# A change to a kernel

A Trainium2 kernel in raw Bass. Each change is traced through the code before it is run; then its result is given, and at the end why.

## The inputs

The reference program's inputs, by name, type and shape:

~~~text
x: float32 [128, 64, 128]
ctx_1024: float32 [128, 64, 128]
_lenS2: int32 [128]
mask_BxS_bf1: bool [128, 64]
L0_attn_WQ: float32 [128, 128]
L0_attn_bQ: float32 [128]
L0_attn_WK: float32 [128, 128]
L0_attn_bK: float32 [128]
L0_attn_WV: float32 [128, 128]
L0_attn_bV: float32 [128]
L0_attn_WO: float32 [8, 128]
L0_attn_bO: float32 [128]
L0_xattn_Wq: float32 [128, 128]
L0_xattn_bq: float32 [128]
L0_xattn_Wk: float32 [128, 128]
L0_xattn_bk: float32 [128]
L0_xattn_Wv: float32 [128, 128]
L0_xattn_bv: float32 [128]
L0_xattn_Wo: float32 [128, 128]
L0_xattn_bo: float32 [128]
L0_ffn_w1: float32 [512, 128]
L0_ffn_conv_w: float32 [512, 1, 3]
L0_ffn_conv_b: float32 [512]
L0_ffn_w2: float32 [128, 512]
L1_attn_Wq: float32 [128, 128]
L1_attn_bq: float32 [128]
L1_attn_Wk: float32 [128, 128]
L1_attn_bk: float32 [128]
L1_attn_Wv: float32 [128, 128]
L1_attn_bv: float32 [128]
L1_attn_Wo: float32 [128, 128]
L1_attn_bo: float32 [128]
L1_attn_gamma: float32 [128]
L1_attn_beta: float32 [128]
L1_xattn_Wq: float32 [128, 128]
L1_xattn_bq: float32 [128]
L1_xattn_Wk: float32 [128, 128]
L1_xattn_bk: float32 [128]
L1_xattn_Wv: float32 [128, 128]
L1_xattn_bv: float32 [128]
L1_xattn_Wf: float32 [128, 128]
L1_xattn_bf: float32 [128]
L1_ffn_router_w: float32 [8, 128]
L1_ffn_gate_proj: float32 [8, 128, 352]
L1_ffn_up_proj: float32 [8, 128, 352]
L1_ffn_down_proj: float32 [8, 352, 128]
L2_attn_ln1_w: float32 [4, 128]
L2_attn_tm_mix_k: float32 [4, 1, 1, 128]
L2_attn_tm_mix_v: float32 [4, 1, 1, 128]
L2_attn_tm_mix_r: float32 [4, 1, 1, 128]
L2_attn_tm_k_w: float32 [4, 128, 128]
L2_attn_tm_v_w: float32 [4, 128, 128]
L2_attn_tm_r_w: float32 [4, 128, 128]
L2_attn_tm_o_w: float32 [4, 128, 128]
L2_attn_time_decay: float32 [4, 128]
L2_attn_time_first: float32 [4, 128]
L2_attn_ln2_w: float32 [4, 128]
L2_attn_cm_mix_k: float32 [4, 1, 1, 128]
L2_attn_cm_mix_r: float32 [4, 1, 1, 128]
L2_attn_cm_k_w: float32 [4, 512, 128]
L2_attn_cm_v_w: float32 [4, 128, 512]
L2_attn_cm_r_w: float32 [4, 128, 128]
L2_attn_lnf_w: float32 [128]
L2_xattn_W: float32 [128, 128]
L2_xattn_b: float32 [128]
L2_ffn_Wg: float32 [128, 8]
L2_ffn_bg: float32 [8]
L2_ffn_W1: float32 [8, 128, 512]
L2_ffn_b1: float32 [8, 512]
L2_ffn_W2: float32 [8, 512, 128]
L2_ffn_b2: float32 [8, 128]
L3_attn_Wq: float32 [128, 128]
L3_attn_bq: float32 [128]
L3_attn_Wk: float32 [128, 128]
L3_attn_bk: float32 [128]
L3_attn_Wv: float32 [128, 128]
L3_attn_bv: float32 [128]
L3_attn_rel_emb: float32 [16, 511]
L3_xattn_Wq1: float32 [128, 512]
L3_xattn_Wk1: float32 [128, 512]
L3_xattn_Wv1: float32 [128, 512]
L3_xattn_Wk2: float32 [128, 512]
L3_xattn_Wv2: float32 [128, 512]
L3_xattn_Wo: float32 [512, 128]
L3_xattn_bo: float32 [128]
L3_ffn_slot_query: float32 [1, 16, 128]
L3_ffn_d_Wq: float32 [128, 128]
L3_ffn_d_Wk: float32 [128, 128]
L3_ffn_d_Wv: float32 [128, 128]
L3_ffn_d_Wo: float32 [128, 128]
L3_ffn_d_bq: float32 [128]
L3_ffn_d_bk: float32 [128]
L3_ffn_d_bv: float32 [128]
L3_ffn_d_bo: float32 [128]
L3_ffn_c_Wq: float32 [128, 128]
L3_ffn_c_Wk: float32 [128, 128]
L3_ffn_c_Wv: float32 [128, 128]
L3_ffn_c_Wo: float32 [128, 128]
L3_ffn_c_bq: float32 [128]
L3_ffn_c_bk: float32 [128]
L3_ffn_c_bv: float32 [128]
L3_ffn_c_bo: float32 [128]
L3_ffn_e_ln_g: float32 [16, 128]
L3_ffn_e_ln_b: float32 [16, 128]
L3_ffn_e_W1: float32 [16, 128, 512]
L3_ffn_e_b1: float32 [16, 512]
L3_ffn_e_Wg: float32 [16, 128, 512]
L3_ffn_e_bg: float32 [16, 512]
L3_ffn_e_W2: float32 [16, 512, 128]
L3_ffn_e_b2: float32 [16, 128]
~~~

## The kernel

This version passes the check below. Parts that the changes do not touch are left out, as marked.

~~~python
from contextlib import ExitStack
import numpy as np
import concourse.bass as bass
from concourse import mybir
F32 = mybir.dt.float32
U8 = mybir.dt.uint8
I32 = mybir.dt.int32
ALU = mybir.AluOpType
ACT = mybir.ActivationFunctionType
AX = mybir.AxisListType.X
P = 128
B, S = 128, 64
# ... lines 13 to 24 left out
    def sb(self, name, shape, dt=F32):
        return self.ctx.enter_context(self.nc.sbuf_tensor(f"{self.name}_{name}", shape, dt))
# ... lines 27 to 31 left out
    def sem(self, name):
        self.semaphores.append(self.nc.alloc_semaphore(f"{self.name}_{name}"))
        return self.semaphores[-1]
# ... lines 35 to 48 left out
    def __init__(self, s, name, width, k, mean, var, eps, after=None):
        self.width, self.k, self.mean, self.var = width, k, mean, var
        self.eps = k["eps5"] if eps == 1e-5 else k["eps6"]
# ... lines 52 to 95 left out
    for _, _, step, at in sorted(steps, key=lambda s: s[:2]):
# ... lines 97 to 109 left out
def interleaved(*groups):
    order = sorted((start + (m - first) * period + place, g, j, m) for g, (first, turns, start, period, steps) in enumerate(groups)
                   for j, (place, _) in enumerate(steps) for m in range(first, first + turns))
    for _, g, j, m in order:
        groups[g][4][j][1](m)
# ... lines 115 to 142 left out
def mha(nc, k, name, cross, w, col, scale, at, out_mult=1.0, has_wo=True, add_q=False, bias=None,
        rowmask=None, centred=True, arriving=None, early=None, ahead=(), in_place=False):
    CT = 256
    NB, NT = CT // S, T // CT
    with ExitStack() as ctx:
# ... lines 148 to 151 left out
        bias_sb = s.sb("bias", [P, 16 * S]) if bias is not None else None
# ... lines 153 to 162 left out
        ps = ctx.enter_context(nc.psum_tensor(f"{name}_ps", [P, 8, BANK], F32))
# ... lines 164 to 175 left out
        PERIOD, place = at
# ... lines 177 to 205 left out
        def log_then_exp(act, dst, from_psum, first, second, t, power, eps=None):
# ... lines 207 to 517 left out
def wide_mha(nc, k, name, cross, w, col, scale, at, out_mult=1.0, has_wo=True, add_q=False, bias=None,
        rowmask=None, centred=True, arriving=None, early=None, ahead=(), by_dve=()):
    CT = 256
    NB, NT = CT // S, T // CT
    with ExitStack() as ctx:
# ... lines 523 to 526 left out
        bias_sb = s.sb("bias", [P, 16 * S]) if bias is not None else None
# ... lines 528 to 537 left out
        ps = ctx.enter_context(nc.psum_tensor(f"{name}_ps", [P, 8, BANK], F32))
# ... lines 539 to 551 left out
        PERIOD, place = at
# ... lines 553 to 572 left out
        def log_then_exp(act, dst, from_psum, first, second, t, power, eps=None):
# ... lines 574 to 578 left out
            act.activation(dst, dst, ACT.Exp, scale=power).then_inc(second, 1)
        @block.sync
        def _(sp):
            if early is None:
                for tile, part in zip(W, w):
                    sp.dma_start(tile[:], part).then_inc(loaded, 16)
# ... lines 585 to 639 left out
        def _(pe):
# ... lines 641 to 716 left out
            def variance(t):
                pe.wait_ge(sq_ready, t + 1)
                pe.matmul(ps[:, 7, CT:2 * CT], k["avg"][:], sq[t % 2][:], start=True, stop=True).then_inc(var_mm, 1)
# ... lines 720 to 746 left out
        def _(act):
# ... lines 748 to 761 left out
            def exponentials(half):
                def step(t):
                    e = E[t % 2][:, 16 * half:16 * half + 16, :]
                    act.wait_ge(sub_ready[half], t + 1)
                    act.activation(e, e, ACT.Exp).then_inc(exp_ready[half], 1)
# ... lines 767 to 772 left out
            def square(t):
# ... lines 774 to 778 left out
                if centred:
                    act.activation(sq[t % 2][:], r[t % 2][:], ACT.Square).then_inc(sq_ready, 1)
                else:
                    act.activation(sq[t % 2][:], ps[:, 7, 0:CT], ACT.Square, bias=bo[:]).then_inc(sq_ready, 1)
# ... lines 783 to 793 left out
        def _(dve):
            dve.tensor_scalar(bk[:], column("bk"), scale, None, ALU.mult).then_inc(bk_ready, 1)
# ... lines 796 to 871 left out
def quantised_ffn(nc, k, early):
    CT, NS, HT = 512, 4, 4
    NT, CLOSE_AFTER = T // CT, 5
    with ExitStack() as ctx:
# ... lines 876 to 886 left out
        ps = ctx.enter_context(nc.psum_tensor("L0_ffn_ps", [P, 8, BANK], F32))
# ... lines 888 to 927 left out
        def _(pe):
            def turn_tokens(t):
# ... lines 930 to 934 left out
                if t == 0:
                    pe.wait_ge(w_abs, 2)
                    pe.matmul(ps[:, 0, 0:2], k["avg"][:], wsum[:], start=True, stop=True).then_inc(w_total, 1)
# ... lines 938 to 995 left out
            def widen(t):
                pe.wait_ge(rs_ready, t // 4 + 1)
                pe.wait_ge(var_ready, min(t + CLOSE_AFTER, NT - 1) + 1)
                if t >= 1:
                    pe.wait_ge(closed, t)
                for j in range(NS):
                    c0 = NS * t + j
                    m = pe.matmul(ps[:, 7, j * P:(j + 1) * P], rs[:, c0:c0 + 1].to_broadcast([P, P]), ident[:],
                                  start=True, stop=True)
                m.then_inc(wide_mm, 1)
# ... lines 1006 to 1010 left out
        def _(act):
# ... lines 1012 to 1018 left out
            def quantise_tokens(t):
# ... lines 1020 to 1023 left out
                for j in range(NS):
                    m = act.activation(xq[u][:, j, :], ps[:, 6, j * P:(j + 1) * P], ACT.Identity, bias=half_round[:],
                                       scale=qs[u][:, 0, j:j + 1])
# ... lines 1027 to 1040 left out
            def silu(half):
                def step(t):
                    part = c[t % 2][:, 2 * half:2 * half + 2, :]
                    act.wait_ge(c_ready[half], t + 1)
                    act.activation(part, part, ACT.Silu).then_inc(silu_ready[half], 1)
# ... lines 1046 to 1066 left out
            def square(t):
# ... lines 1068 to 1070 left out
                act.activation(sq[t % 2][:], x_of(t), ACT.Square).then_inc(sq_ready, 1)
            def rstd(t):
                if t % 4 < 3:
                    return
                part = slice(NS * (t - 3), NS * (t + 1))
                act.wait_ge(var_ready, t + 1)
                act.preload_act_table_set("natural_log_exp_and_others")
                act.activation(rs[:, part], var[:, part], ACT.Ln, bias=k["eps5"]).then_inc(ln_ready, 1)
                act.wait_ge(ln_ready, t // 4 + 1)
                act.activation(rs[:, part], rs[:, part], ACT.Exp, scale=-0.5).then_inc(rs_ready, 1)
# ... lines 1081 to 1086 left out
        def _(dve):
            dve.memset(half_round[:], ROUND).then_inc(round_set, 1)
            def token_scales(u, j, part, src, sem, t):
                dve.tensor_reduce(amax[u][:, j, part], src, AX, ALU.max, apply_absolute_value=True).then_inc(sem, 1)
# ... lines 1091 to 1094 left out
                dve.reciprocal(qs[u][:, j, part], qinv[u][:, j, part]).then_inc(sem, 1)
# ... lines 1096 to 1173 left out
def linear_attention(nc, k, early, col):
    CT, NS = 512, 4
    NB, NT = CT // S, T // CT
    with ExitStack() as ctx:
# ... lines 1178 to 1183 left out
        kv, at = s.sbs("kv", [P, 2, NS, P]), s.sbs("at", [P, CT])
        ra, sa, h, rb, sb = (s.sbs(n, [P, CT]) for n in ("ra", "sa", "h", "rb", "sb"))
        ps = ctx.enter_context(nc.psum_tensor("L1_attn_ps", [P, 8, BANK], F32))
# ... lines 1187 to 1208 left out
        def _(pe):
# ... lines 1210 to 1265 left out
            def variance_a(t):
# ... lines 1267 to 1269 left out
                pe.matmul(ps[:, 7, :], k["avg"][:], sa[t % 2][:], start=True, stop=True).then_inc(va_mm, 1)
# ... lines 1271 to 1274 left out
            def variance_b(t):
                pe.wait_ge(sqb_ready, t + 1)
                pe.wait_ge(lna_ready, t + 1)
                pe.matmul(ps[:, 7, :], k["avg"][:], sb[t % 2][:], start=True, stop=True).then_inc(vb_mm, 1)
# ... lines 1279 to 1282 left out
        def _(act):
            act.preload_act_table_set("natural_log_exp_and_others")
            def exp_keys(t):
                u = t % 2
                act.wait_ge(k_low, t + 1)
                act.activation(low_k[u][:], low_k[u][:], ACT.Exp).then_inc(k_exp, 1)
            def exp_queries(t):
                u = t % 2
                act.wait_ge(q_low, t + 1)
                act.activation(low_q[u][:], low_q[u][:], ACT.Exp).then_inc(q_exp, 1)
            def square_keys(t):
# ... lines 1294 to 1296 left out
                act.activation(ks[t % 2][:], fk[t % 2][:], ACT.Square).then_inc(k_sq, 1)
            def key_scale(t):
                act.wait_ge(ks_mm, t + 1)
                act.activation(ks[t % 2][:], ps[:, 3, :], ACT.Ln, bias=k["eps6"]).then_inc(ks_ln, 1)
                act.wait_ge(ks_ln, t + 1)
                act.activation(ks[t % 2][:], ks[t % 2][:], ACT.Exp, scale=-0.5).then_inc(ks_ready, 1)
# ... lines 1303 to 1312 left out
            def square_a(t):
# ... lines 1314 to 1316 left out
                act.activation(sa[t % 2][:], ra[t % 2][:], ACT.Square).then_inc(sqa_ready, 1)
            def rstd_a(t):
                act.wait_ge(va_mm, t + 1)
                act.activation(sa[t % 2][:], ps[:, 7, :], ACT.Ln, bias=k["eps6"]).then_inc(lna_ready, 1)
                act.wait_ge(lna_ready, t + 1)
                act.activation(sa[t % 2][:], sa[t % 2][:], ACT.Exp, scale=-0.5).then_inc(rsa_ready, 1)
            def square_b(t):
# ... lines 1324 to 1326 left out
                act.activation(sb[t % 2][:], rb[t % 2][:], ACT.Square).then_inc(sqb_ready, 1)
            def rstd_b(t):
                act.wait_ge(vb_mm, t + 1)
                act.activation(sb[t % 2][:], ps[:, 7, :], ACT.Ln, bias=k["eps5"]).then_inc(lnb_ready, 1)
                act.wait_ge(lnb_ready, t + 1)
                act.activation(sb[t % 2][:], sb[t % 2][:], ACT.Exp, scale=-0.5).then_inc(rsb_ready, 1)
# ... lines 1333 to 1404 left out
def routed_experts(nc, k, d, name, early, ahead=()):
    gated = name == "L1_ffn"
    NE, NT, RING = 8, T // P, 8
    SLOTS = 2 * NT + NE
    TURNS = SLOTS // RING
    F = d[name + "_up"].shape[2]
    FT = -(-F // P)
    rows = [min(P, F - P * a) for a in range(FT)]
    UP = 2 * F if gated else F
    CT, NQ, QT = 4 * P, T // (4 * P), 4
    xrows = nc.dram_tensor(name + "_xrows", (T, P), F32, kind="Internal").ap()
    yrows = nc.dram_tensor(name + "_yrows", ((2 * NT + SLOTS) * P, P), F32, kind="Internal").ap()
    with ExitStack() as ctx:
        s = Scope(nc, ctx, name)
        wide = s.sb("wide", [P, P + NE])
# ... lines 1420 to 1424 left out
        iota, ticket, before, total_of, resets, dump, rank = (
            k[x] for x in ("iota", "ticket", "before", "ones", "resets", "dump", "rank"))
        lg, pr, hot1, hot2, eq, both, slot, upto = (s.sb(x, [P, NE, NT]) for x in (
            "lg", "pr", "hot1", "hot2", "eq", "both", "slot", "upto"))
        small = s.sb("small", [P, 6, NT])
# ... lines 1430 to 1449 left out
        ps = s.psum("ps")
# ... lines 1451 to 1470 left out
        def _(sp):
# ... lines 1472 to 1484 left out
            for v in range(RING):
                sp.wait_ge(scattered[v], 16 * TURNS)
# ... lines 1487 to 1511 left out
        def _(pe):
            pe.wait_ge(wide_ready, 1)
            for g, js in enumerate(parts3):
                if g >= 4:
                    pe.wait_ge(tok_ready, g - 3)
                for a, j in enumerate(js):
                    r = pe.matmul(ps[0][:, g % 4, a * (P + NE):(a + 1) * (P + NE)], xres[:, j * P:(j + 1) * P], wide[:],
# ... lines 1519 to 1533 left out
            def tokens(t):
                pe.wait_ge(gathered[t % RING], 16 * (t // RING + 1))
                pe.wait_ge(xT_ready, t + 1)
                pe.transpose(ps[0][:, 3, 0:P], xg[t % RING][:], ident[:]).then_inc(x_mm, 1)
# ... lines 1538 to 1564 left out
            staggered(SLOTS, 1, (0, tokens), (1.1, expand), (2.75, turn), (4.4, contract))
# ... lines 1566 to 1574 left out
            def variance(q):
# ... lines 1576 to 1578 left out
                pe.matmul(ps[q // 2 % 2][:, 2 + q % 2, :], k["avg"][:], sq[q % 3], start=True, stop=True) \
# ... lines 1580 to 1582 left out
        def _(act):
# ... lines 1584 to 1595 left out
            def centre(first, last):
                for n in range(first, last):
# ... lines 1598 to 1601 left out
                    act.activation(mT[0][0:height, 0:P], block, ACT.Copy, scale=-1.0 / P, accum_out=mean[0:height, j:j + 1]) \
# ... lines 1603 to 1607 left out
            act.activation(pr[:], lg[:], ACT.Exp).then_inc(exp_ready, 1)
            act.wait_ge(second_ready, 1)
            act.activation(small[:, 3:5, :], small[:, 3:5, :], ACT.Exp).then_inc(exp_ready, 1)
            act.wait_ge(hi_ready, 2)
            for g in range(GROUPS):
                if g >= 2:
                    act.wait_ge(col_ready, g - 1)
                for n in range(3):
                    j = 8 * g + 5 + n
                    act.activation(apart[:, 3 * (g % 2) + n, :], iota[:], ACT.Square, bias=neg_hi[:, j:j + 1]).then_inc(apart_ready, 1)
                if g >= 3:
                    act.wait_ge(inv_mm, g - 2)
                for n in range(3):
                    j = 8 * g + 5 + n
                    act.wait_ge(apart_ready, 3 * g + n + 1)
                    h = act.activation(col_hot[g % 3][:, 5 + n, :], apart[:, 3 * (g % 2) + n, :], ACT.Relu,
                                       bias=ticket[:, j:j + 1], scale=neg_ticket[:, j:j + 1])
# ... lines 1625 to 1649 left out
            def weigh(q):
                v = q % 4
                act.wait_ge(y_loaded[v], 32 * (q // 4 + 1))
                for a in range(2):
                    j = 4 * q + a
                    z = act.activation(ya[v][:, a, :], ya[v][:, a, :], ACT.Identity, scale=wt[:, 0, j:j + 1])
                z.then_inc(weighed, 1)
            def square(q):
                act.wait_ge(xc_mm, q + 1)
                act.activation(sq[q % 3], ps[q // 2 % 2][:, q % 2, :], ACT.Square).then_inc(sq_ready, 1)
            def rstd(q):
# ... lines 1661 to 1663 left out
                act.activation(rs[q % 3], ps[q // 2 % 2][:, 2 + q % 2, :], ACT.Ln, bias=k["eps5"]).then_inc(ln_ready, 1)
                act.wait_ge(ln_ready, q + 1)
                act.activation(rs[q % 3], rs[q % 3], ACT.Exp, scale=-0.5).then_inc(rs_ready, 1)
            staggered(NQ, 2.7, (0, weigh), (3.3, square), (6.4, rstd))
        @block.vector
        def _(dve):
            dve.sem_inc(xT_ready, 1)
            dve.sem_inc(y_ready, 1)
            dve.tensor_copy(wide[:, P:P + NE], k[name + "_router"][:])
            dve.tensor_copy(wide[:, 0:P], ident[:]).then_inc(wide_ready, 1)
# ... lines 1674 to 1687 left out
            def first_of(marked, hot):
                then(dve.tensor_reduce(small[:, 5, :], over_experts(marked), AX, ALU.max))
                dve.tensor_tensor(hot[:], rank3, by_token(small[:, 5, :]), ALU.is_equal).then_inc(hot_ready, 1)
            then(dve.memset(small[:, 3, :], 0.0))
# ... lines 1692 to 1702 left out
            then(dve.tensor_reduce(small[:, 0, :], over_experts(lg), AX, ALU.max))
            dve.tensor_tensor(lg[:], lg[:], by_token(small[:, 0, :]), ALU.subtract).then_inc(shifted, 1)
# ... lines 1705 to 1709 left out
            dve.tensor_reduce(small[:, 4, :], over_experts(slot), AX, ALU.max).then_inc(route, 1)
            steps[0] += 1
            dve.wait_ge(route, steps[0])
            then(dve.tensor_tensor(eq[:], slot[:], by_token(small[:, 4, :]), ALU.is_equal))
# ... lines 1714 to 1768 left out
            then(dve.tensor_reduce(small[:, 1, :], over_experts(pr), AX, ALU.add))
            then(dve.reciprocal(small[:, 2, :], small[:, 1, :]))
            then(dve.tensor_tensor(wt[:], small[:, 3:5, :], small[:, 2:3, :].to_broadcast([P, 2, NT]), ALU.mult))
            if gated:
                then(dve.tensor_tensor(small[:, 3, :], wt[:, 0, :], wt[:, 1, :], ALU.add))
                then(dve.reciprocal(small[:, 4, :], small[:, 3, :]))
                then(dve.tensor_tensor(wt[:], wt[:], small[:, 4:5, :].to_broadcast([P, 2, NT]), ALU.mult))
# ... lines 1776 to 1824 left out
def rwkv(nc, k, d, ahead=()):
    NL, CT = 4, 512
    NT, NB, S1, FT = T // CT, CT // S, S + 1, 4
# ... lines 1828 to 1833 stand in the diff
        now, old = s.sb("now", [P, NL * 3, P]), s.sb("old", [P, NL * 3, P])
        rnow = s.sb("rnow", [P, NL, P])
        wo, wck, wcv = s.sb("wo", [P, NL, P]), s.sb("wck", [P, NL, FT * P]), s.sb("wcv", [P, NL, FT, P])
        col = s.sb("col", [P, NL, 9])
        tnow, told, cnow, cold = (s.sb("tnow", [P, NL, 3]), s.sb("told", [P, NL, 3]), s.sb("cnow", [P, NL, 2]),
                                  s.sb("cold", [P, NL, 2]))
# ... lines 1840 to 1845 stand in the diff
        gv, dn, er, er2, mix, rmix, rmix2 = (s.sb(x, [P, CT]) for x in ("gv", "dn", "er", "er2", "mix", "rmix", "rmix2"))
        kmix, = (s.sb(x, [P, CT]) for x in ("kmix",))
        rl = s.sb("rl", [P, FT, CT])
        ps = s.psum("ps")[0]
        col_loaded, w_steps, rate_exp, ready = (s.sem(x) for x in ("col_loaded", "w_steps", "rate_exp", "ready"))
        w_loaded = [s.sem(f"w_loaded{l}") for l in range(NL)]
        sq1, var1_mm, ln1, rs1, h1, k_mm, v_mm, r_mm, rc, er_exp, er_ready, mx = (s.sem(x) for x in (
            "sq1", "var1_mm", "ln1", "rs1", "h1", "k_mm", "v_mm", "r_mm", "rc", "er_exp", "er_ready", "mx"))
        ab_arg, ab_ready, g_raw, g_arg, g_ready, bv_ready, den_ready, num_ready, gv_ready, top, low, low_r = (
            s.sem(x) for x in ("ab_arg", "ab_ready", "g_raw", "g_arg", "g_ready", "bv_ready", "den_ready", "num_ready",
                               "gv_ready", "top", "low", "low_r"))
        ln_low, rec, wkv, o_mm, xc2, sq2, var2_mm, ln2, rs2, h2, half_mix, mixed = (s.sem(x) for x in (
            "ln_low", "rec", "wkv", "o_mm", "xc2", "sq2", "var2_mm", "ln2", "rs2", "h2", "half_mix", "mixed"))
        half_kmix, kmixed = (s.sem(x) for x in ("half_kmix", "kmixed"))
        half_rmix, rmixed, half_rmix2, rmixed2 = (s.sem(x) for x in ("half_rmix", "rmixed", "half_rmix2", "rmixed2"))
# ... lines 1861 to 1866 stand in the diff
        LOADS = 6
        def at(m):
# ... lines 1869 to 1875 left out
        def tokens(t):
            return t.rearrange("p b t -> p (b t)")
        @block.sync
        def _(sp):
# ... lines 1880 to 1882 left out
            for l in range(NL):
# ... lines 1884 to 1886 left out
                    sp.dma_start(tile[:, l, :], wkvro[l, :, j, :]).then_inc(w_loaded[l], 16)
                sp.dma_start(wck[:, l, :], d["L2_attn_wck"][l]).then_inc(w_loaded[l], 16)
# ... lines 1889 to 1901 stand in the diff
            def keys(m):
                pe.wait_ge(kmixed, m + 1)
# ... lines 1904 to 1906 left out
                if m:
                    pe.wait_ge(ab_arg, m)
                    pe.wait_ge(g_raw, m)
                pe.matmul(ps[:, 2, :], now[:, 3 * at(m)[0], :], kmix[:], start=True, stop=True).then_inc(k_mm, 1)
            def values(m):
                pe.wait_ge(h1, m + 1)
# ... lines 1913 to 1916 left out
            def receptance(m):
                pe.wait_ge(rmixed, m + 1)
                if m:
                    pe.wait_ge(rc, m)
                pe.matmul(ps[:, 4, :], now[:, 3 * at(m)[0] + 2, :], rmix[:], start=True, stop=True).then_inc(r_mm, 1)
# ... lines 1922 to 1939 stand in the diff
            def receptance2(m):
                l = at(m)[0]
# ... lines 1942 to 1945 left out
            def contract(m, half):
                pe.wait_ge((sra, srb)[half], m + 1)
                if not half:
                    pe.wait_ge(rrc, m + 1)
                for a in (2 * half, 2 * half + 1):
                    r = pe.matmul(ps[:, 7, :], wcv[:, at(m)[0], a, :], rl[:, a, :], start=(a == 0), stop=(a == FT - 1))
# ... lines 1952 to 1955 left out
            def end_sum(m):
                e = m - TURNS
                bank = 2 + e % 2
                pe.wait_ge(h1, m + 1)
                if e == 0:
                    pe.wait_ge(ab_arg, TURNS)
                    pe.wait_ge(g_raw, TURNS)
                elif e == 1:
                    pe.wait_ge(bv_ready, TURNS)
                    pe.wait_ge(gv_ready, TURNS)
                else:
                    pe.wait_ge(eclosed, e - 1)
                pe.matmul(ps[:, bank, :], center[:], xres[:, e * CT:(e + 1) * CT], start=True, stop=False)
                pe.matmul(ps[:, bank, :], endw[:], hp1[:, :, 1:S1], start=False, stop=True).then_inc(er_mm, 1)
            def end_variance2(m):
                e = m - TURNS
                pe.wait_ge(esq2, e + 1)
                if e:
# ... lines 1974 to 1980 stand in the diff
                            (60.2, lambda m: hidden(m, 1)), (63.6, lambda m: contract(m, 0)),
                            (65.1, lambda m: contract(m, 1)), (70.0, centred))),
                        (TURNS, NT, END, END_PERIOD, ((-1.7, variance1), (11.9, end_sum), (14.7, end_variance2))))
        @block.scalar
        def _(act):
            act.preload_act_table_set("natural_log_exp_and_others")
            act.wait_ge(col_loaded, 32)
            act.activation(rate[:], col[:, :, 4], ACT.Exp).then_inc(rate_exp, 1)
            def square1(m):
                if m >= NT:
                    act.wait_ge(xc3, m - NT + 1)
                if m:
                    act.wait_ge(var1_mm, m)
                act.activation(sqa[:], before(m), ACT.Square).then_inc(sq1, 1)
# ... lines 1995 to 2004 stand in the diff
                if m % NT == 0:
                    act.wait_ge(ready, m // NT + 1)
                if m:
                    act.wait_ge(r_mm, m)
                act.activation(flat(rmix[:]), hp1[:, :, 1:S1], ACT.Identity, scale=tnow[:, l, 2:3]).then_inc(half_rmix, 1)
            def half_mixed_k(m):
                l = at(m)[0]
                act.wait_ge(h1, m + 1)
# ... lines 2013 to 2016 left out
                act.activation(flat(kmix[:]), hp1[:, :, 1:S1], ACT.Identity, scale=tnow[:, l, 0:1]).then_inc(half_kmix, 1)
            def exp_r(m):
                act.wait_ge(rc, m + 1)
                act.activation(er[:], er[:], ACT.Exp, scale=-1.0).then_inc(er_exp, 1)
            def ln_r(m):
                act.wait_ge(er_exp, m + 1)
                act.activation(er[:], er[:], ACT.Ln, bias=1.0).then_inc(er_ready, 1)
            def exp_ab(m):
                act.wait_ge(ab_arg, m + 1)
                e2 = ex[:, 1:3, :, :].rearrange("p j b t -> p (j b) t")[:, :, 1:S]
                act.activation(e2, e2, ACT.Exp).then_inc(ab_ready, 1)
            def exp_g(m):
                act.wait_ge(g_arg, m + 1)
                act.activation(ex[:, 0, :, 1:S], ex[:, 0, :, 1:S], ACT.Exp).then_inc(g_ready, 1)
            def ln_denominator(m):
# ... lines 2032 to 2034 left out
                act.activation(tokens(dl[:]), dn[:], ACT.Ln).then_inc(ln_low, 1)
            def reciprocal(m):
                act.wait_ge(low_r, m + 1)
                act.activation(tokens(dl[:]), tokens(dl[:]), ACT.Exp, scale=-1.0).then_inc(rec, 1)
            def square2(m):
                act.wait_ge(xc2, m + 1)
                if m:
                    act.wait_ge(var2_mm, m)
                act.activation(sqb[:], xw[:, at(m)[1]], ACT.Square).then_inc(sq2, 1)
# ... lines 2044 to 2053 stand in the diff
                if m:
                    act.wait_ge(kkb_mm, m)
                act.activation(flat(mix[:]), hp2[:, :, 1:S1], ACT.Identity, scale=cnow[:, l, 0:1]).then_inc(half_mix, 1)
            def half_mixed_r2(m):
                l = at(m)[0]
                act.wait_ge(h2, m + 1)
                if m:
                    act.wait_ge(rr_mm, m)
                act.activation(flat(rmix2[:]), hp2[:, :, 1:S1], ACT.Identity, scale=cnow[:, l, 1:2]).then_inc(half_rmix2, 1)
            def rectified(m, half):
                act.wait_ge((kka_mm, kkb_mm)[half], m + 1)
# ... lines 2065 to 2073 stand in the diff
            def ln_rr(m):
                act.wait_ge(er2_exp, m + 1)
                act.activation(er2[:], er2[:], ACT.Ln, bias=1.0).then_inc(er2_ln, 1)
            def sigmoid_rr(m):
                act.wait_ge(er2_ln, m + 1)
                act.activation(er2[:], er2[:], ACT.Exp, scale=-1.0).then_inc(er2_ready, 1)
            def end_square2(m):
                e = m - TURNS
                act.wait_ge(er_mm, e + 1)
                if e:
                    act.wait_ge(evar2, e)
                else:
                    act.wait_ge(r_mm, TURNS)
                act.activation(rmix[:], ps[:, 2 + e % 2, :], ACT.Square).then_inc(esq2, 1)
            def end_rstd2(m):
# ... lines 2089 to 2105 stand in the diff
        @block.gpsimd
        def _(pool):
            def denominator(m):
# ... lines 2109 to 2113 left out
            def denominator_r(m):
                pool.wait_ge(ln_low, m + 1)
                pool.wait_ge(er_ready, m + 1)
                pool.tensor_tensor(tokens(dl[:]), er[:], tokens(dl[:]), ALU.add).then_inc(low_r, 1)
            def quotient(m):
                pool.wait_ge(rec, m + 1)
# ... lines 2120 to 2126 stand in the diff
                pool.tensor_tensor(hp2[:, :, 1:S1], flat(xw[:, at(m)[1]]), flat(rsb[:]), ALU.mult).then_inc(h2, 1)
            def numerator(m):
                pool.wait_ge(gv_ready, m + 1)
# ... lines 2130 to 2132 left out
            staggered(TURNS, PERIOD, (28.1, numerator), (19.2, denominator), (30.1, denominator_r), (34.9, quotient), (39.3, normal2))
        @block.vector
        def _(dve):
# ... lines 2136 to 2160 left out
            def prepare(l):
# ... lines 2162 to 2164 left out
                then(dve.tensor_reduce(wo_mean[:, l:l + 1], wo[:, l, :], AX, ALU.add))
                then(dve.tensor_scalar(wo_mean[:, l:l + 1], wo_mean[:, l:l + 1], 1.0 / P, None, ALU.mult))
                then(dve.tensor_scalar(wo[:, l, :], wo[:, l, :], wo_mean[:, l:l + 1], None, ALU.subtract))
# ... lines 2168 to 2174 stand in the diff
                    dve.wait_ge(kmixed, m)
                    dve.wait_ge(v_mm, m)
                    dve.wait_ge(rmixed, m)
                dve.tensor_tensor(hp1[:, :, 1:S1], flat(before(m)), flat(rsa[:]), ALU.mult).then_inc(h1, 1)
            def mix_r(m):
                l = at(m)[0]
                dve.wait_ge(half_rmix, m + 1)
                dve.scalar_tensor_tensor(flat(rmix[:]), hp1[:, :, 0:S], told[:, l, 2:3], flat(rmix[:]), ALU.mult, ALU.add) \
# ... lines 2183 to 2193 left out
            def running_max(m):
                dve.wait_ge(k_mm, m + 1)
                if m:
                    dve.wait_ge(ab_arg, m)
                    dve.wait_ge(g_raw, m)
                dve.tensor_tensor_scan(tokens(mm[:]), tokens(decay[:, at(m)[0], :, :]), ps[:, 2, :], LOW, ALU.add, ALU.max) \
                    .then_inc(mx, 1)
            def exponents_ab(m):
# ... lines 2202 to 2206 left out
                dve.scalar_tensor_tensor(ex[:, 1, :, 1:S], mm[:, :, 0:S - 1], rate[:, l:l + 1], mm[:, :, 1:S], ALU.add, ALU.subtract)
                dve.tensor_tensor(ex[:, 2, :, 1:S], flat(ps[:, 2, :])[:, :, 1:S], mm[:, :, 1:S], ALU.subtract).then_inc(ab_arg, 1)
            def exponent_g(m):
# ... lines 2210 to 2214 left out
                dve.scalar_tensor_tensor(ex[:, 0, :, 1:S], flat(ps[:, 2, :])[:, :, 1:S], col[:, l, 5:6], mm[:, :, 0:S - 1],
                                         ALU.add, ALU.subtract).then_inc(g_raw, 1)
            def clamp_g(m):
                dve.wait_ge(g_raw, m + 1)
# ... lines 2219 to 2225 left out
            def scan_den(m):
# ... lines 2227 to 2229 left out
                dve.tensor_tensor_scan(tokens(den[:]), tokens(ex[:, 1, :, :]), tokens(ex[:, 2, :, :]), 0.0, ALU.mult, ALU.add) \
                    .then_inc(den_ready, 1)
            def scan_num(m):
# ... lines 2233 to 2235 left out
                dve.tensor_tensor_scan(tokens(num[:]), tokens(ex[:, 1, :, :]), tokens(bv[:]), 0.0, ALU.mult, ALU.add) \
                    .then_inc(num_ready, 1)
            def bonus(m):
# ... lines 2239 to 2243 left out
            def residual1(m):
                dve.wait_ge(o_mm, m + 1)
                dve.tensor_tensor(xw[:, at(m)[1]], before(m), ps[:, 1, :], ALU.add).then_inc(xc2, 1)
            def mix_k(m):
# ... lines 2248 to 2250 left out
                    .then_inc(mixed, 1)
            def mix_r2(m):
                l = at(m)[0]
# ... lines 2254 to 2262 stand in the diff
                    dve.wait_ge(z_mm, m)
                dve.tensor_scalar(er2[:], ps[:, 7, :], -40.0, None, ALU.max).then_inc(rrc, 1)
            def gated(m):
                dve.wait_ge(er2_ready, m + 1)
                dve.wait_ge(vv_mm, 2 * m + 2)
                dve.tensor_tensor(er2[:], er2[:], ps[:, 7, :], ALU.mult).then_inc(z, 1)
            def residual2(m):
                dve.wait_ge(z_mm, m + 1)
# ... lines 2271 to 2283 stand in the diff
                        (TURNS, NT, END, END_PERIOD, ((10.2, normal1), (25.1, end_close))))
def padded_attention(nc, k, d, col, early, ahead):
    CT = 512
    NB, NP, NT, RING = CT // S, CT // P, T // CT, 4
    SCALE = float(P) ** -0.5
    with ExitStack() as ctx:
# ... lines 2290 to 2297 left out
        at, sq, rs = s.sbs("at", [P, CT]), s.sbs("sq", [P, CT]), s.sbs("rs", [P, CT])
        ps = ctx.enter_context(nc.psum_tensor("L2_xattn_ps", [P, 8, BANK], F32))
# ... lines 2300 to 2310 left out
        tokens = d["ctx_tokens"]
# ... lines 2312 to 2314 left out
        def _(sp):
            for stage in ahead:
                stage.load(sp)
            for t in range(NT):
                if t >= RING:
                    sp.wait_ge(o_mm, t - RING + 1)
                for j in range(2):
                    for half in range(2):
                        b = t * NB + 4 * j + 2 * half
                        sp.dma_start(ct[t % RING][64 * half:64 * half + 64, j, :, :],
                                     tokens[b:b + 2].rearrange("b k f -> k b f")).then_inc(ct_loaded[t % RING], 16)
# ... lines 2326 to 2334 left out
        def _(pe):
# ... lines 2336 to 2374 left out
            def variance(t):
# ... lines 2376 to 2378 left out
                pe.matmul(ps[:, 6, :], k["avg"][:], sq[t % 2][:], start=True, stop=True).then_inc(var_mm, 1)
# ... lines 2380 to 2382 left out
        def _(act):
            act.preload_act_table_set("natural_log_exp_and_others")
            def exponentials(t):
                act.wait_ge(sub_ready, t + 1)
                act.activation(E[t % 2][:], E[t % 2][:], ACT.Exp, scale=SCALE).then_inc(exp_ready, 1)
# ... lines 2388 to 2400 left out
            def square(t):
# ... lines 2402 to 2404 left out
                act.activation(sq[t % 2][:], x_of(t), ACT.Square).then_inc(sq_ready, 1)
            def rstd(t):
# ... lines 2407 to 2409 left out
                act.activation(rs[t % 2][:], ps[:, 6, :], ACT.Ln, bias=k["eps5"]).then_inc(ln_ready, 1)
                act.wait_ge(ln_ready, t + 1)
                act.activation(rs[t % 2][:], rs[t % 2][:], ACT.Exp, scale=-0.5).then_inc(rs_ready, 1)
# ... lines 2413 to 2415 left out
        def _(dve):
# ... lines 2417 to 2429 left out
            def by_pair(part):
                return part.rearrange("p (a o) -> p a o", o=1).to_broadcast([P, NP, S])
# ... lines 2432 to 2475 left out
def joint_attention(nc, k, early, col):
    CT, NB, HP, DJ = 256, 4, 4, 64
    INNER = 2 * HP * DJ
    NT = T // CT
    with ExitStack() as ctx:
# ... lines 2481 to 2489 left out
        ps = ctx.enter_context(nc.psum_tensor("L3_xattn_ps", [P, 8, BANK], F32))
# ... lines 2491 to 2536 left out
        def _(pe):
# ... lines 2538 to 2556 left out
            def scores(j):
                def step(t):
# ... lines 2559 to 2564 left out
                    for hp in range(HP):
                        for h2 in range(2):
                            for b2 in range(2):
                                b = 2 * j + b2
                                m = pe.matmul(to[64 * b2:64 * b2 + 64, h2, hp * P:(hp + 1) * P],
                                              Qt[u][64 * h2:64 * h2 + 64, hp, b * S:(b + 1) * S],
                                              Kt[u][64 * h2:64 * h2 + 64, hp, :, b * S:(b + 1) * S],
# ... lines 2572 to 2625 left out
        def _(act):
            act.preload_act_table_set("natural_log_exp_and_others")
            def copy_keys(name, src, mm, ready):
                def step(t):
                    act.wait_ge(mm, t + 1)
# ... lines 2631 to 2641 left out
            def exponent(j):
                def step(t):
                    act.wait_ge(sub_ready[j], t + 1)
                    act.activation(E[t % 2][:, j], E[t % 2][:, j], ACT.Exp).then_inc(exp_ready[j], 1)
# ... lines 2646 to 2657 left out
            def square(t):
# ... lines 2659 to 2661 left out
                act.activation(sq[t % 2][:], r[t % 2][:], ACT.Square).then_inc(sq_ready, 1)
            def log_var(t):
# ... lines 2664 to 2666 left out
                act.activation(rs[t % 2][:], ps[:, 6 + t % 2, CT:2 * CT], ACT.Ln, bias=k["eps5"]).then_inc(ln_ready, 1)
            def rstd(t):
                act.wait_ge(ln_ready, t + 1)
                act.activation(rs[t % 2][:], rs[t % 2][:], ACT.Exp, scale=-0.5).then_inc(rs_ready, 1)
# ... lines 2671 to 2747 left out
def slot_experts(nc, k, d, col, out, stored):
    CT, NP, NS, NE, FT = 512, 4, 16, 16, 4
    NB, NT, HELD = CT // S, T // CT, 8
# ... lines 2751 to 2774 left out
def slot_gather(nc, k, d, cc, x_of, slots, load_expert, ecol, ecol_loaded):
    CT, NP, NS = 512, 4, 16
    NB, NT, HELD = CT // S, T // CT, 8
# ... lines 2778 to 2790 left out
        D, half = s.sbs("D", [P, NB, 8, NS]), s.sbs("half", [P, NB, 4, NS])
        ps = ctx.enter_context(nc.psum_tensor("L3_gather_ps", [P, 8, BANK], F32))
# ... lines 2793 to 2956 left out
def slot_mlps(nc, k, slots, load_expert, w, w_loaded, ecol, ecol_loaded, ahead):
    NS, NE, FT, HELD, NQ = 16, 16, 4, 8, 4
    w1, wg, w2 = w
    with ExitStack() as ctx:
# ... lines 2961 to 2964 left out
        ps = ctx.enter_context(nc.psum_tensor("L3_mlps_ps", [P, 8, BANK], F32))
# ... lines 2966 to 2979 left out
        def _(pe):
            for q in range(NQ):
                pe.matmul(ps[:, q, :], k["center"][:], flat[:, q * BANK:(q + 1) * BANK], start=True, stop=True).then_inc(xc_mm, 1)
            for q in range(NQ):
                pe.wait_ge(sq_ready, q + 1)
                pe.matmul(ps[:, 4 + q, :], k["avg"][:], rs[q][:], start=True, stop=True).then_inc(var_mm, 1)
# ... lines 2986 to 3007 left out
        def _(act):
            act.preload_act_table_set("natural_log_exp_and_others")
            for q in range(NQ):
                act.wait_ge(xc_mm, q + 1)
                act.activation(rs[q][:], ps[:, q, :], ACT.Square).then_inc(sq_ready, 1)
            for q in range(NQ):
                act.wait_ge(var_mm, q + 1)
                act.activation(rs[q][:], ps[:, 4 + q, :], ACT.Ln, bias=k["eps5"]).then_inc(ln_ready, 1)
            for q in range(NQ):
                act.wait_ge(ln_ready, q + 1)
                act.activation(rs[q][:], rs[q][:], ACT.Exp, scale=-0.5).then_inc(rs_ready, 1)
# ... lines 3019 to 3031 left out
        def _(dve):
# ... lines 3033 to 3036 left out
            def scale(e):
# ... lines 3038 to 3054 left out
def slot_combine(nc, k, early, cc, x_of, slots, out, stored):
    CT, NP, NS = 512, 4, 16
    NB, NT = CT // S, T // CT
    SCALE = DH ** -0.5
    ident = k["ident"]
    with ExitStack() as ctx:
# ... lines 3061 to 3069 left out
        at, sq, rs = s.sbs("at", [P, CT]), s.sbs("sq", [P, CT]), s.sbs("rs", [P, CT])
        ps = ctx.enter_context(nc.psum_tensor("L3_combine_ps", [P, 8, BANK], F32))
# ... lines 3072 to 3088 left out
        def _(pool):
# ... lines 3090 to 3092 left out
            def own_heads(to, tile, t):
                part = tile[:, :, t * NB:(t + 1) * NB].rearrange("p s (b o) -> p b o s", o=1).to_broadcast([P, NB, 8, NS])
# ... lines 3095 to 3111 left out
        def _(pe):
# ... lines 3113 to 3175 left out
            def variance(t):
                pe.wait_ge(sq_ready, t + 1)
                pe.matmul(ps[:, 7, :], k["avg"][:], sq[t % 2][:], start=True, stop=True).then_inc(var_mm, 1)
# ... lines 3179 to 3182 left out
        def _(act):
# ... lines 3184 to 3187 left out
            def copy_queries(t):
# ... lines 3189 to 3191 left out
                act.activation(Qt[t % 2][:], ps[:, 5, :], ACT.Identity, bias=b_in[:], scale=SCALE).then_inc(q_ready, 1)
# ... lines 3193 to 3200 left out
            def exponentials(t):
                act.wait_ge(sub_ready, t + 1)
                act.activation(E[t % 2][:], E[t % 2][:], ACT.Exp).then_inc(exp_ready, 1)
# ... lines 3204 to 3209 left out
            def square(t):
# ... lines 3211 to 3213 left out
                act.activation(sq[t % 2][:], x_of(t), ACT.Square).then_inc(sq_ready, 1)
            def rstd(t):
# ... lines 3216 to 3218 left out
                act.activation(rs[t % 2][:], ps[:, 7, :], ACT.Ln, bias=k["eps5"]).then_inc(ln_ready, 1)
                act.wait_ge(ln_ready, t + 1)
                act.activation(rs[t % 2][:], rs[t % 2][:], ACT.Exp, scale=-0.5).then_inc(rs_ready, 1)
# ... lines 3222 to 3443 left out
~~~

## The check

Each version is built for the chip and then run in the instruction-level simulator with its race detector on. The run must end, and the outputs must be finite and agree with the reference within bounds. A version can fail by a data race, a semaphore race, a deadlock, NaN or inf, wrong values, a read of memory that it has not written, or a refusal by the build. The simulator fills memory that was never written with NaN and refuses most reads of bytes that still belong to an earlier tile.

## Change 1, to the kernel above

~~~diff
--- before.py
+++ after.py
@@ -1828,6 +1828,7 @@
     TURNS, PERIOD = NL * NT, 17.9
     END, END_PERIOD = TURNS * PERIOD + -1.0, 7.184657726639579
     LOW, GAP, RANGE = -1e38, 40.0, -40.0
+    flat_rows = nc.dram_tensor("L2_attn_rstd", (6, CT), F32, kind="Internal").ap()
     with ExitStack() as ctx:
         s = Scope(nc, ctx, "L2_attn", flights=1)
         xw = s.sb("xw", [P, T])
@@ -1840,6 +1841,7 @@
         rate, decay = s.sb("rate", [P, NL]), s.sb("decay", [P, NL, NB, S])
         wo_mean, lnf, endw = s.sb("wo_mean", [P, NL]), s.sb("lnf", [P, 1]), s.sb("endw", [P, P])
         sqa, rsa, sqb, rsb = (s.sb(x, [P, CT]) for x in ("sqa", "rsa", "sqb", "rsb"))
+        va, vb, ve = (s.sb(x, [P, P]) for x in ("va", "vb", "ve"))
         hp1, hp2 = s.sb("hp1", [P, NB, S1]), s.sb("hp2", [P, NB, S1])
         mm, num, den, dl = (s.sb(x, [P, NB, S]) for x in ("mm", "num", "den", "dl"))
         ex, bv = s.sb("ex", [P, 3, NB, S]), s.sb("bv", [P, NB, S])
@@ -1861,6 +1863,7 @@
         kka_mm, kkb_mm, rr_mm, relu, sra, srb, vv_mm, rrc, er2_exp, er2_ln, er2_ready, z, z_mm, xc3 = (s.sem(x) for x in (
             "kka_mm", "kkb_mm", "rr_mm", "relu", "sra", "srb", "vv_mm", "rrc", "er2_exp", "er2_ln", "er2_ready", "z",
             "z_mm", "xc3"))
+        kept1, kept2, ekept, wide1, wide2, ewide = (s.sem(x) for x in ("kept1", "kept2", "ekept", "wide1", "wide2", "ewide"))
         er_mm, esq2, evar2, eln2, ers2, eclosed = (s.sem(x) for x in ("er_mm", "esq2", "evar2", "eln2", "ers2", "eclosed"))
         block = ctx.enter_context(nc.Block())
         xres, center, avg, eps = k["x"], k["center"], k["avg"], k["eps5"]
@@ -1889,13 +1892,58 @@
                 sp.dma_start(wcv[:, l, :, :], d["L2_attn_wcv"][l].rearrange("(a p) o -> p a o", p=P)).then_inc(w_loaded[l], 16)
             for stage in ahead:
                 stage.load(sp)
+            def keep(small, at, kept):
+                sp.dma_start(flat_rows[at:at + 1, :].rearrange("o (j c) -> (o j) c", j=4), small[0:P:32, :]).then_inc(kept, 16)
+            def widen(wide, at, landed):
+                sp.dma_start(wide, flat_rows[at:at + 1, :].to_broadcast([P, CT])).then_inc(landed, 16)
+            def keep1(m):
+                sp.wait_ge(rs1, m + 1)
+                if m >= 2:
+                    sp.wait_ge(wide1, 16 * (m - 1))
+                keep(va, m % 2, kept1)
+            def widen1(m):
+                sp.wait_ge(kept1, 16 * (m + 1))
+                if m:
+                    sp.wait_ge(h1, m)
+                widen(rsa[:], m % 2, wide1)
+            def keep2(m):
+                sp.wait_ge(rs2, m + 1)
+                if m >= 2:
+                    sp.wait_ge(wide2, 16 * (m - 1))
+                keep(vb, 2 + m % 2, kept2)
+            def widen2(m):
+                sp.wait_ge(kept2, 16 * (m + 1))
+                if m:
+                    sp.wait_ge(h2, m)
+                widen(rsb[:], 2 + m % 2, wide2)
+            def end_keep(m):
+                e = m - TURNS
+                sp.wait_ge(ers2, e + 1)
+                if e >= 2:
+                    sp.wait_ge(ewide, 16 * (e - 1))
+                keep(ve, 4 + e % 2, ekept)
+            def end_widen(m):
+                e = m - TURNS
+                sp.wait_ge(ekept, 16 * (e + 1))
+                if e:
+                    sp.wait_ge(eclosed, e)
+                else:
+                    sp.wait_ge(ab_arg, TURNS)
+                    sp.wait_ge(g_raw, TURNS)
+                widen(tokens(mm[:]), 4 + e % 2, ewide)
+            interleaved((0, TURNS, 0, PERIOD, ((-5.0, keep1), (-2.0, widen1), (41.0, keep2), (44.0, widen2))),
+                        (TURNS, NT, END, END_PERIOD, ((-1.0, keep1), (2.0, widen1), (14.0, end_keep), (17.0, end_widen))))
         @block.tensor
         def _(pe):
+            def mean_square(to, squares):
+                for j in range(4):
+                    r = pe.matmul(to[32 * j:32 * j + 32, :], avg[:, 0:32], squares[:, j * P:(j + 1) * P], start=True, stop=True)
+                return r
             def variance1(m):
                 pe.wait_ge(sq1, m + 1)
                 if m:
                     pe.wait_ge(ln1, m)
-                pe.matmul(ps[:, 0, :], avg[:], sqa[:], start=True, stop=True).then_inc(var1_mm, 1)
+                mean_square(ps[:, 0, 0:P], sqa).then_inc(var1_mm, 1)
             def mixed_in(bank, j, l):
                 pe.matmul(ps[:, bank, :], now[:, 3 * l + j, :], hp1[:, :, 1:S1], start=True, stop=False)
                 return pe.matmul(ps[:, bank, :], old[:, 3 * l + j, :], hp1[:, :, 0:S], start=False, stop=True)
@@ -1922,18 +1970,20 @@
             def output(m):
                 pe.wait_ge(wkv, m + 1)
                 if m:
-                    pe.wait_ge(ln2, m)
+                    pe.wait_ge(xc2, m)
                 pe.matmul(ps[:, 1, :], wo[:, at(m)[0], :], gv[:], start=True, stop=True).then_inc(o_mm, 1)
             def variance2(m):
                 pe.wait_ge(sq2, m + 1)
-                pe.matmul(ps[:, 1, :], avg[:], sqb[:], start=True, stop=True).then_inc(var2_mm, 1)
+                if m:
+                    pe.wait_ge(ln2, m)
+                mean_square(ps[:, 0, P:2 * P], sqb).then_inc(var2_mm, 1)
             def hidden(m, half):
                 pe.wait_ge(mixed, m + 1)
                 if half:
                     pe.wait_ge(relu, 2 * m + 1)
                 elif m:
                     pe.wait_ge(xc3, m)
-                    pe.wait_ge(srb, m)
+                    pe.wait_ge(relu, 2 * m)
                 for a in (2 * half, 2 * half + 1):
                     r = pe.matmul(ps[:, 5 + a % 2, :], wck[:, at(m)[0], a * P:(a + 1) * P], mix[:], start=True, stop=True)
                 r.then_inc((kka_mm, kkb_mm)[half], 1)
@@ -1974,7 +2024,7 @@
                     pe.wait_ge(eln2, e)
                 else:
                     pe.wait_ge(rc, TURNS)
-                pe.matmul(ps[:, 4, :], avg[:], rmix[:], start=True, stop=True).then_inc(evar2, 1)
+                mean_square(ps[:, 4, 0:P], rmix).then_inc(evar2, 1)
             interleaved((0, TURNS, 0, PERIOD, (
                             (-4.1, variance1), (15.7, keys), (18.4, values), (22.3, receptance), (39.6, output),
                             (44.8, variance2), (54.9, lambda m: hidden(m, 0)), (54.2, receptance2),
@@ -1995,10 +2045,10 @@
             def rstd1(m):
                 act.wait_ge(var1_mm, m + 1)
                 if m:
-                    act.wait_ge(h1, m)
-                act.activation(rsa[:], ps[:, 0, :], ACT.Ln, bias=eps).then_inc(ln1, 1)
+                    act.wait_ge(kept1, 16 * m)
+                act.activation(va[:], ps[:, 0, 0:P], ACT.Ln, bias=eps).then_inc(ln1, 1)
                 act.wait_ge(ln1, m + 1)
-                act.activation(rsa[:], rsa[:], ACT.Exp, scale=-0.5).then_inc(rs1, 1)
+                act.activation(va[:], va[:], ACT.Exp, scale=-0.5).then_inc(rs1, 1)
             def half_mixed_r(m):
                 l = at(m)[0]
                 act.wait_ge(h1, m + 1)
@@ -2044,10 +2094,10 @@
             def rstd2(m):
                 act.wait_ge(var2_mm, m + 1)
                 if m:
-                    act.wait_ge(h2, m)
-                act.activation(rsb[:], ps[:, 1, :], ACT.Ln, bias=eps).then_inc(ln2, 1)
+                    act.wait_ge(kept2, 16 * m)
+                act.activation(vb[:], ps[:, 0, P:2 * P], ACT.Ln, bias=eps).then_inc(ln2, 1)
                 act.wait_ge(ln2, m + 1)
-                act.activation(rsb[:], rsb[:], ACT.Exp, scale=-0.5).then_inc(rs2, 1)
+                act.activation(vb[:], vb[:], ACT.Exp, scale=-0.5).then_inc(rs2, 1)
             def half_mixed(m):
                 l = at(m)[0]
                 act.wait_ge(h2, m + 1)
@@ -2065,9 +2115,10 @@
                 if m:
                     act.wait_ge(vv_mm, 2 * m - 1 + half)
                 act.activation(rl[:, 2 * half:2 * half + 2, :], ps[:, 5:7, :], ACT.Relu).then_inc(relu, 1)
-            def squared(m):
-                act.wait_ge(relu, 2 * m + 1)
-                act.activation(rl[:, 0:2, :], rl[:, 0:2, :], ACT.Square).then_inc(sra, 1)
+            def squared(m, half):
+                act.wait_ge(relu, 2 * m + 1 + half)
+                part = rl[:, 2 * half:2 * half + 2, :]
+                act.activation(part, part, ACT.Square).then_inc((sra, srb)[half], 1)
             def exp_rr(m):
                 act.wait_ge(rrc, m + 1)
                 act.activation(er2[:], er2[:], ACT.Exp, scale=-1.0).then_inc(er2_exp, 1)
@@ -2089,17 +2140,14 @@
                 e = m - TURNS
                 act.wait_ge(evar2, e + 1)
                 if e:
-                    act.wait_ge(eclosed, e)
-                else:
-                    act.wait_ge(ab_arg, TURNS)
-                    act.wait_ge(g_raw, TURNS)
-                act.activation(tokens(mm[:]), ps[:, 4, :], ACT.Ln, bias=eps).then_inc(eln2, 1)
+                    act.wait_ge(ekept, 16 * e)
+                act.activation(ve[:], ps[:, 4, 0:P], ACT.Ln, bias=eps).then_inc(eln2, 1)
                 act.wait_ge(eln2, e + 1)
-                act.activation(tokens(mm[:]), tokens(mm[:]), ACT.Exp, scale=-0.5).then_inc(ers2, 1)
+                act.activation(ve[:], ve[:], ACT.Exp, scale=-0.5).then_inc(ers2, 1)
             interleaved((0, TURNS, 0, PERIOD, (
                             (-21.7, square1), (13.2, half_mixed_r), (5.9, half_mixed_k), (-6.4, rstd1), (26.1, exp_r), (26.2, ln_r),
                             (24.1, ln_denominator), (16.4, exp_ab), (16.9, exp_g), (30.2, reciprocal),
-                            (37.0, square2), (39.2, rstd2), (44.3, half_mixed), (42.1, half_mixed_r2), (52.5, lambda m: rectified(m, 0)), (53.7, squared),
+                            (37.0, square2), (39.2, rstd2), (44.3, half_mixed), (42.1, half_mixed_r2), (52.5, lambda m: rectified(m, 0)), (53.7, lambda m: squared(m, 0)), (61.0, lambda m: squared(m, 1)),
                             (56.8, lambda m: rectified(m, 1)),
                             (56.0, exp_rr), (59.1, ln_rr), (59.9, sigmoid_rr))),
                         (TURNS, NT, END, END_PERIOD, ((-12.6, square1), (-2.2, rstd1), (7.8, end_square2), (12.9, end_rstd2))))
@@ -2120,7 +2168,7 @@
                 pool.wait_ge(top, m + 1)
                 pool.tensor_tensor(gv[:], gv[:], tokens(dl[:]), ALU.mult).then_inc(wkv, 1)
             def normal2(m):
-                pool.wait_ge(rs2, m + 1)
+                pool.wait_ge(wide2, 16 * (m + 1))
                 if m:
                     pool.wait_ge(mixed, m)
                     pool.wait_ge(rmixed2, m)
@@ -2168,7 +2216,7 @@
                 dve.sem_inc(ready, 1)
             prepare(0)
             def normal1(m):
-                dve.wait_ge(rs1, m + 1)
+                dve.wait_ge(wide1, 16 * (m + 1))
                 if m > TURNS:
                     dve.wait_ge(er_mm, m - TURNS)
                 elif m:
@@ -2254,9 +2302,6 @@
                 dve.wait_ge(half_rmix2, m + 1)
                 dve.scalar_tensor_tensor(flat(rmix2[:]), hp2[:, :, 0:S], cold[:, l, 1:2], flat(rmix2[:]), ALU.mult, ALU.add) \
                     .then_inc(rmixed2, 1)
-            def squared(m):
-                dve.wait_ge(relu, 2 * m + 2)
-                dve.tensor_tensor(rl[:, 2:4, :], rl[:, 2:4, :], ps[:, 5:7, :], ALU.mult).then_inc(srb, 1)
             def clamp_rr(m):
                 dve.wait_ge(rr_mm, m + 1)
                 if m:
@@ -2271,13 +2316,13 @@
                 dve.tensor_tensor(xw[:, at(m)[1]], xw[:, at(m)[1]], ps[:, 5, :], ALU.add).then_inc(xc3, 1)
             def end_close(m):
                 e = m - TURNS
-                dve.wait_ge(ers2, e + 1)
+                dve.wait_ge(ewide, 16 * (e + 1))
                 dve.wait_ge(er_mm, e + 1)
                 dve.tensor_tensor(xres[:, e * CT:(e + 1) * CT], ps[:, 2 + e % 2, :], tokens(mm[:]), ALU.mult).then_inc(eclosed, 1)
             interleaved((0, TURNS, 0, PERIOD, (
                             (14.5, normal1), (24.0, mix_r), (15.6, mix_key), (32.7, clamp_r), (21.0, running_max), (22.7, exponents_ab),
                             (23.0, exponent_g), (24.7, clamp_g), (27.7, weighted), (28.8, scan_den), (31.7, scan_num),
-                            (33.1, bonus), (46.4, residual1), (57.9, mix_k), (55.5, mix_r2), (67.7, squared),
+                            (33.1, bonus), (46.4, residual1), (57.9, mix_k), (55.5, mix_r2),
                             (62.1, clamp_rr),
                             (73.2, gated), (75.7, residual2))),
                         (1, NL - 1, PERIOD, PERIOD, ((-20.1, prepare),)),
~~~

### Trace

1. The diff, hunk by hunk.
- DRAM `flat_rows` (6, 512). SBUF `va`, `vb`, `ve`, each [128, 128] F32. Semaphores kept1/2, ekept, wide1/2, ewide.
- SP gains keep1, widen1, keep2, widen2, end_keep and end_widen.
- PE gains `mean_square`. Variance1 goes to bank 0 columns 0:128 and variance2 moves from bank 1 to bank 0 columns 128:256. The end variance goes to bank 4 columns 0:128.
- `output` waits xc2 instead of ln2. `hidden` waits relu instead of srb.
- ACT runs Ln and Exp into va, vb and ve, and takes both `squared` halves. The DVE `squared` is removed.
- normal1, normal2 and end_close wait on wide1, wide2 and ewide.

2. Values of `mean_square`. For j=0..3 the stationary operand is `avg[:, 0:32]` (K=128, M=32). The moving operand is columns 128j:128j+128, and the output is partitions 32j:32j+32. Each start clears its own quadrant only, as the Trainium skill's PSUM page gives the zero region. All 128 rows are therefore written, with each quadrant's 32 rows alike if avg is uniform. Its fill is not printed, but its use as an average across partitions implies it. The Ln and Exp then read only written bytes. The last matmul carries the increment, and matmuls complete in program order.

3. The DRAM round trip. `small[0:P:32, :]` picks rows 0, 32, 64, 96, and row j holds tokens 128j onward. The target row viewed as `(o j) c -> [4,128]` puts them in order. The broadcast reads 512 values into each of 128 partitions, matching rsa [128, 512]. The source repeats, which is allowed; the destination names each element once.

4. Semaphores of the DMAs. On SP, keep1(m) at -5.0 is followed by widen1(m) at -2.0, which waits kept1 16(m+1). So one keep is in flight at a time. widen1(m) waits h1 ≥ m, and normal1(m-1) had waited wide1 16m, so widens do not overlap either. Row reuse: keep1(2) waits wide1 16, so row 0 has been read. Overwriting va in rstd1(m) waits kept1 16m. The second pair has the same shape, with h2. At the end, ve waits ekept 16e, and mm waits ab_arg and g_raw 64, then eclosed e. No count can be met by a wrong increment.

5. Does SP's order deadlock? Relative to turn m, SP runs widen2(m-1) 26.1, keep1(m+2) 30.8, widen1(m+2) 33.8, keep2(m) 41.0, widen2(m) 44.0. ACT has rstd1(m+2) at 29.4 needing keep1(m+1) at 12.9, and rstd2(m) at 39.2 needing keep2(m-1) at 23.1. widen1(m+2) needs DVE normal1(m+1) at 32.4, which needs widen1(m+1) at 15.9. Every edge goes back to earlier trips. In the tail, end_widen(64) at 1161.6 precedes end_close(64) at 1169.7, and the ers2 chain runs through end_sum(64), which needs widen1(64) at 1146.6. No cycle shows in the printed lines; the loads of `ahead` stages stand before these and their bodies are left out.

6. Hidden and squared. hidden(m,0) writes banks 5 and 6 and waits relu 2m, so rectified(m-1,1) has read them, and xc3 m covers residual2's read of bank 5. No DVE read of these banks remains from `squared`. rectified(m,0) waits vv_mm 2m-1, so the first half of rl was consumed. squared(m,1) waits relu 2m+2 and increments srb once per turn. contract(m,1) waits srb m+1. This holds.

7. output(m) waits xc2 m, which follows residual1's read of bank 1, now the only printed reader of that bank. This closes.

8. Bank 0 is now shared by two chains. PE writes both column halves; ACT reads 0:128 in rstd1 and 128:256 in rstd2. The Trainium skill's PSUM page says a write and a read by two engines collide per bank and quadrant even at disjoint columns. Both sides span all quadrants. First direction: may variance2(m) at 44.8 overlap the Ln of rstd1(m+2)? It waits sq2 ≥ m+1, from ACT square2(m) at 37.0. rstd1(m+2) stands at 29.4, earlier in ACT's strict FIFO. In the steady state this is ordered.

9. Second direction: variance1(m+3) stands at -4.1+53.7 = 49.6, after variance2(m) at 44.8. It waits sq1 ≥ m+4, from ACT square1(m+3) at 32.0, and ln1 ≥ m+3, from rstd1(m+2) at 29.4. Both precede rstd2(m) at 39.2, so neither covers its Ln. Between them on PE stand contract(m-1,0) at 45.7 and contract(m-1,1) at 47.2. The latter waits srb ≥ m, from ACT squared(m-1,1) at 43.1, which is behind rstd2(m). A middle trip is therefore ordered through srb.

10. Trip m=0: contract(-1,·) does not exist. PE positions from 44.8 to 49.6 then hold variance2(0) and variance1(3) only. The other steps modulo 17.9 (keys 15.7, values 0.5, receptance 4.4, output 3.8, receptance2 0.5, hidden 1.2 and 6.5, centred 16.3) all miss the interval 9.0 to 13.8. variance1(3) needs sq1 ≥ 4 and ln1 ≥ 3, both from ACT instructions earlier than square2(0), whose sq2 variance2(0) already awaited. So PE starts writing bank 0 columns 0:128 directly after variance2(0). Meanwhile var2_mm = 1 releases `act.activation(vb[:], ps[:, 0, P:2 * P], ACT.Ln...)` on the same bank. Nothing orders the two.

11. The tail. variance1(65) is at 1150.1 and rstd1(65) on ACT at 1149.6. square2(62) is at 1146.8, before it, and variance2(62) at 1154.6. variance2(62) waits sq2 63 and ln2 62, neither behind rstd1(65). hidden(61,1) at 1152.1 between them waits relu 123, from 1144.4. So variance2(62) does not wait for the Ln of rstd1(65); but rstd2(62), at 1149.0 before it on ACT, waits var2_mm 63, which orders the two.

12. Remaining places. end_variance2 into bank 4 waits eln2 or rc, with ACT its only later reader. The three new tiles add 1.5 KiB per partition, which is small.

13. Weighing. Values, counts and slots trace correctly. The fault met first is bank 0 at turn 0: PE's variance1(3) against ACT's Ln in rstd2(0), with no wait between them. The bytes are disjoint, so the failure depends on the check treating a PSUM bank as one resource, which its class of bank conflicts indicates. The forecast is a data race on a PSUM bank.

Verdict before the run: it fails with a data race (chance of passing: 33 in 100).

### Result

The version failed with a data race.

~~~text
PsumBankConflict: PSUM bank conflict (core 0): Activation READ(L2_attn_ps0) and the earlier PE WRITE(L2_attn_ps0) both use PSUM bank 0, partitions 0-31, and nothing orders them: the earlier instruction is PE instruction #10543 and engine Activation is only synchronized with PE instructions through #10542.
Prior Instruction I-33689 :  PE Matmult wait:S[L2_attn_ln1]>=3 out=[dt.float32@L2_attn_ps0_set:[[4096, 32], [1, 128]]] in=[dt.float32@L2_attn_sqa_set:[[512, 128], [1, 128]], dt.float32@main_avg_set:[[128, 128], [1, 32]]] start_tensor_calc=True stop_tensor_calc=True tile_size=(128, 32) tile_position=(0, 0) 
Current Instruction I-37026 : ACT Activation wait:S[L2_attn_var2_mm]>=1 out=[dt.float32@L2_attn_vb_set:[[128, 128], [1, 128]]] in=[dt.float32@L2_attn_ps0_set+128:[[4096, 128], [1, 128]], dt.float32@main_misc_set+1:[[3, 128], [1, 1]], 1, 0] func=ActivationFunctionType.Ln  update:S[L2_attn_ln2]++1
~~~

## Trying a fix

Step 10 found this: PE #10543, waiting `ln1` >= 3, is `variance1(3)`; the Activation waiting `var2_mm` >= 1 is `rstd2(0)`'s Ln. Bank 1 for variance 2 separates the chains; `output` again waits `ln2`. Cross-waits in bank 0 would need separate tail counts.

~~~diff
--- before.py
+++ after.py
@@ -1971,5 +1971,5 @@
                 pe.wait_ge(wkv, m + 1)
                 if m:
-                    pe.wait_ge(xc2, m)
+                    pe.wait_ge(ln2, m)
                 pe.matmul(ps[:, 1, :], wo[:, at(m)[0], :], gv[:], start=True, stop=True).then_inc(o_mm, 1)
             def variance2(m):
@@ -1977,5 +1977,5 @@
                 if m:
                     pe.wait_ge(ln2, m)
-                mean_square(ps[:, 0, P:2 * P], sqb).then_inc(var2_mm, 1)
+                mean_square(ps[:, 1, 0:P], sqb).then_inc(var2_mm, 1)
             def hidden(m, half):
                 pe.wait_ge(mixed, m + 1)
@@ -2096,5 +2096,5 @@
                 if m:
                     act.wait_ge(kept2, 16 * m)
-                act.activation(vb[:], ps[:, 0, P:2 * P], ACT.Ln, bias=eps).then_inc(ln2, 1)
+                act.activation(vb[:], ps[:, 1, 0:P], ACT.Ln, bias=eps).then_inc(ln2, 1)
                 act.wait_ge(ln2, m + 1)
                 act.activation(vb[:], vb[:], ACT.Exp, scale=-0.5).then_inc(rs2, 1)
~~~

Bank 0 then has one chain, closed by `ln1`. In bank 1, `sq2` carries `xc2`, so `variance2` follows `residual1`'s read, and `ln2` holds the next `output` behind the Ln. That wait names an earlier turn and stood there before the change, so a new cycle is unlikely. The main risk is a second fault in the DMA round trip or in the tail, hidden by the first; its printed counts hold. Chance of passing: 82 in 100.

The patched version passed the check.

The run confirms the cause, and the patched version was not run on a chip. The patch cures the fault: the two variances no longer share a bank. It gives up the shared bank 0 and the relaxed wait of `output`, which again waits for the Ln. The `ln2` wait left in `variance2` is now redundant. Waits in both directions on bank 0 are the other place to mend, untested.

## Why change 1 failed

The deciding rule is that a PE write and an ACT read of one bank and quadrant need an order even at disjoint columns. The Trainium skill's PSUM page states it, and by that page an overlap on a chip raises PSUM_COLLISION and can spoil the read; whether this pair overlaps in time is not run. Before the change, bank 0 held variance 1 alone as far as the printed lines show, and in bank 1 `output`'s wait on `ln2` kept PE behind the Ln.

The trace in hindsight. The forecast was right, and step 10 decided it. Step 9 correctly showed that `contract(m-1,1)`, through srb, orders later trips.

Step 5 is false in "Every edge goes back to earlier trips": `normal1(m+1)` waits for `widen1(m+1)`, and `keep1(m)` waits rs1 m+1, both same-trip edges. Its finding of no cycle survives.

Step 2 assumed a uniform `avg`, whose fill is left out. The result settles step 13's doubt: the checker treats disjoint columns of a bank as a conflict.

To carry over. When a PSUM result moves into spare columns of a bank that another chain uses, check each access of one engine against each access of another engine to the same bank and quadrant, in both directions. Do so for the first and last trips too, where a step that orders the steady state may be absent.
